# A change to a kernel

A Trainium2 kernel in Tile. Each change is traced through the code before it is run; then its result is given, and at the end why.

## The inputs

From the reference program:

~~~python
kernel_name = 'mk_recurrent_d1_jaxref_r4_487fc5'
def setup_inputs(seed: int=0):
    np.random.seed(seed)
    _w = jnp.asarray
    def _L0_attn_setup():
        import jax, jax.numpy as jnp
        import numpy as np
        HIDDEN = 512
        KEY = 512
        EPS = 1e-05
        key = jax.random.key(seed)
        k1, k2, k3 = jax.random.split(key, 3)
        B, S = (4, 512)
        x = jax.random.normal(k1, (B, S, HIDDEN), dtype=jnp.float32)
        bq = 1.0 / np.sqrt(HIDDEN)
        qkv = jax.random.uniform(k2, (HIDDEN, KEY * 3), minval=-bq, maxval=bq, dtype=jnp.float32)
        bo = 1.0 / np.sqrt(KEY)
        o_proj = jax.random.uniform(k3, (KEY, HIDDEN), minval=-bo, maxval=bo, dtype=jnp.float32)
        gamma = jnp.ones((HIDDEN,), dtype=jnp.float32)
        beta = jnp.zeros((HIDDEN,), dtype=jnp.float32)
        return {'x': x, 'qkv': qkv, 'o_proj': o_proj, 'gamma': gamma, 'beta': beta}
    _L0_attn_in = _L0_attn_setup()
    def _L0_ffn_setup():
        import jax, jax.numpy as jnp
        import numpy as np
        E, TOP_K, D, H = (8, 2, 512, 352)
        B, S = (2, 512)
        key = jax.random.key(seed)
        ks = jax.random.split(key, 8)
        x = jax.random.normal(ks[0], (B, S, D), dtype=jnp.float32)
        gate_w = jax.random.normal(ks[1], (E, D), dtype=jnp.float32) * (1.0 / np.sqrt(D))
        gate_b = jax.random.normal(ks[2], (E,), dtype=jnp.float32) * 0.01
        bias = jnp.zeros((E,), dtype=jnp.float32)
        w1 = jax.random.normal(ks[3], (E, H, D), dtype=jnp.float32) * (1.0 / np.sqrt(D))
        b1 = jax.random.normal(ks[4], (E, H), dtype=jnp.float32) * 0.01
        w2 = jax.random.normal(ks[5], (E, D, H), dtype=jnp.float32) * (1.0 / np.sqrt(H))
        b2 = jax.random.normal(ks[6], (E, D), dtype=jnp.float32) * 0.01
        return {'x': x, 'gate_w': gate_w, 'gate_b': gate_b, 'bias': bias, 'w1': w1, 'b1': b1, 'w2': w2, 'b2': b2}
    _L0_ffn_in = _L0_ffn_setup()
    _d = {'L0_attn_x': _L0_attn_in['x'], 'L0_attn_qkv': _L0_attn_in['qkv'], 'L0_attn_o_proj': _L0_attn_in['o_proj'], 'L0_attn_gamma': _L0_attn_in['gamma'], 'L0_attn_beta': _L0_attn_in['beta'], 'L0_ffn_gate_w': _L0_ffn_in['gate_w'], 'L0_ffn_gate_b': _L0_ffn_in['gate_b'], 'L0_ffn_bias': _L0_ffn_in['bias'], 'L0_ffn_w1': _L0_ffn_in['w1'], 'L0_ffn_b1': _L0_ffn_in['b1'], 'L0_ffn_w2': _L0_ffn_in['w2'], 'L0_ffn_b2': _L0_ffn_in['b2']}
    _x0 = _d['L0_attn_x']
    _d['L0_attn_x'] = jax.random.normal(jax.random.fold_in(jax.random.key(seed), 1), (2, 2048, 512), dtype=_x0.dtype)
    del _x0
    return _d
~~~

## The kernel

This version passes the check below. Parts that the changes do not touch are left out, as marked.

~~~python
import math
from contextlib import ExitStack
import concourse.bass as bass
import concourse.tile as tile
from concourse import mybir
from concourse.bass import ts
from concourse.masks import make_identity
from concourse._compat import with_exitstack
F32 = mybir.dt.float32
BF16 = mybir.dt.bfloat16
I32 = mybir.dt.int32
U16 = mybir.dt.uint16
AF = mybir.ActivationFunctionType
ALU = mybir.AluOpType
AX = mybir.AxisListType
PSUM = bass.MemoryType.PSUM
DRAM = bass.MemoryType.DRAM
P = 128
# ... lines 19 to 37 left out
):
    nc = tc.nc
    B, S, D = x.shape
    E, _, H = w1_t.shape
    KEY = o_proj.shape[0]
    NT = B * S // P
    BT = 4
    TB = BT * P
    NB = NT // BT
    NBB = S // TB
    ND = D // P
# ... lines 49 to 52 left out
    HALF = P // 2
    FULL = -((E * (P - 1) - 2 * NT * P) // P)
    NS = -(-((2 * NT * P + E * (HALF - 1)) // HALF) // 2)
# ... lines 56 to 60 left out
    dram = ctx.enter_context(tc.tile_pool(name="dram", bufs=1, space=DRAM))
    ZW = 2 * D + 32
    zu_d = dram.tile([NT * P, ZW], U16, name="zu_d")
    y_d = dram.tile([NS * P, D], F32, name="y_d")
    kt_d = [dram.tile([P, ND, TB], F32, name=f"kt_d{b}") for b in range(NB)]
    qt_d = [dram.tile([P, ND, TB], F32, name=f"qt_d{b}") for b in range(NB)]
    v_d = [dram.tile([P, BT, D], F32, name=f"v_d{b}") for b in range(NB)]
    zu_rows = zu_d.rearrange("(n p) d -> p n d", p=P)
    y_rows = y_d.rearrange("(n p) d -> p n d", p=P)
    const = ctx.enter_context(tc.tile_pool(name="const", bufs=1))
    ident = const.tile([P, P], F32, name="ident")
    make_identity(nc, ident)
    gam = const.tile([P, ND], F32, name="gam")
    bet = const.tile([P, ND], F32, name="bet")
    posi = [const.tile([P, NT], I32, name=f"posi{k}") for k in range(2)]
    share = [const.tile([P, 1, NT], F32, name=f"share{k}") for k in range(2)]
    toki = const.tile([P, NSP], I32, name="toki")
    eidi = const.tile([P, NJ], I32, name="eidi")
    b1sel = const.tile([P, NH, NJ], F32, name="b1sel")
    xscale = const.tile([P, NT], F32, name="xscale")
    xshift = const.tile([P, NT], F32, name="xshift")
    def rstd_of(pool, v, n, tag):
        def small(t):
            return pool.tile([P, BT, n], F32, name=f"{t}_{tag}", tag=f"{t}_{tag}")
# ... lines 85 to 89 left out
        nc.vector.tensor_tensor(c, r, r, ALU.mult)
        nc.vector.tensor_tensor(c, c, v, ALU.mult)
        nc.vector.tensor_scalar(c, c, -0.5, 1.5, ALU.mult, ALU.add)
        rr = small("rr")
        nc.vector.tensor_tensor(rr, r, c, ALU.mult)
# ... lines 95 to 97 left out
    right = lambda st, **k: st.enter_context(tc.tile_pool(side="right", **k))
    psum = lambda st, **k: st.enter_context(tc.tile_pool(space=PSUM, **k))
    kp = right(stage_a, name="kp", bufs=BT)
    mp = right(stage_a, name="mp", bufs=1)
    stg = right(stage_a, name="stg", bufs=4)
    ps_p = psum(stage_a, name="ps_p", bufs=ND)
    wqk = mp.tile([P, ND, D], F32, name="wqk")
    wvo = mp.tile([P, ND, D], F32, name="wvo")
    norm_a = ExitStack()
    xp = right(norm_a, name="xp", bufs=2)
    zp = right(norm_a, name="zp", bufs=BT)
    ztp = right(norm_a, name="ztp", bufs=1)
    zup = right(norm_a, name="zup", bufs=3)
    sm = right(norm_a, name="sm", bufs=2)
    fp = right(norm_a, name="fp", bufs=1)
    ps_t = psum(norm_a, name="ps_t", bufs=2)
    ps_g = psum(norm_a, name="ps_g", bufs=1)
    zus = [zup.tile([P, ZW], U16, name=f"zu_{i}", tag=f"zu_{i}", bufs=1) for i in range(BT)]
    for zu in zus:
        nc.gpsimd.memset(zu[:, 2 * D :], 0)
    xin = {}
    def load(b):
        xt = xp.tile([P, BT, D], F32, name=f"x_{b}", tag="x")
        for t in range(BT):
# ... lines 122 to 133 stand in the diff
        nc.sync.dma_start(out=gw[:, :, :E], in_=gate_wt.rearrange("(c p) e -> p c e", p=P))
        for c, (h0, hn) in enumerate(HCH):
            nc.sync.dma_start(out=b1s[:hn, c, :], in_=b1_t[h0 : h0 + hn, :])
        nc.sync.dma_start(out=gb[:, :, 0], in_=gate_b.to_broadcast([P, E]))
        nc.sync.dma_start(out=gbias[:, :, 0], in_=gate_bias.to_broadcast([P, E]))
    w1 = []
    def load_w1(e):
        if e == 0:
            w1p = wp.enter_context(tc.tile_pool(name="w1p", bufs=1, reuse_waits="tile"))
            w1.append(w1p.tile([P, E, ND, H], F32, name="w1"))
        nc.sync.dma_start(
# ... lines 145 to 149 left out
    parts = [raw.tile([P, NK, D], F32, name=f"w_{i}", tag=f"w_{i}") for i in range(4)]
    def load_raw(c, pair):
        for i, queue in zip(pair, (nc.sync, nc.scalar)):
            cuts = (0, P, D) if c == 0 and i == 0 else (0, D)
            for at in (slice(*cut) for cut in zip(cuts, cuts[1:])):
                queue.dma_start(out=parts[i][:, c, at], in_=srcs[i][ts(c, P), at])
    def fold(dst, lhs, rhs, scale):
        pws = [ps_p.tile([P, D], F32, name=f"pw_{r}", tag="pp") for r in range(ND)]
        for c in range(NK):
            for r in range(ND):
                nc.tensor.matmul(
                    pws[r], lhsT=lhs[:, c, ts(r, P)], rhs=rhs[:, c, :],
                    start=(c == 0), stop=(c == NK - 1),
# ... lines 163 to 169 stand in the diff
    def norm(b):
        norm_stats(b)
        norm_rows(b)
    def norm_stats(b):
        xt = xin[b]
        mv = sm.tile([P, BT, 2], F32, name=f"mv_{b}", tag="mv")
        for t in range(BT):
            st = sm.tile([P, 6], F32, name=f"st_{b}_{t}", tag="st")
            nc.vector.bn_stats(st, xt[:, t, :])
            nc.vector.bn_aggr(mv[:, t, :], st)
        va = sm.tile([P, BT, 2], F32, name=f"va_{b}", tag="va")
        nc.vector.tensor_scalar(va[:, :, 0:1], mv[:, :, 1:2], EPS, None, ALU.add)
        nc.vector.tensor_scalar(
            va[:, :, 1:2], mv[:, :, 1:2], 1.0 + EPS, EPS * EPS, ALU.mult, ALU.add
        )
        stats[b] = mv, va, rstd_of(sm, va, 2, "a")
    def norm_rows(b):
        xt = xin.pop(b)
        mv, va, rs = stats.pop(b)
        zs = []
        for t in range(BT):
            z = zp.tile([P, D], F32, name=f"z_{b}_{t}", tag="z")
            nc.vector.tensor_scalar(
                z, xt[:, t, :], mv[:, t, 0:1], rs[:, t, 1:2], ALU.subtract, ALU.mult
            )
            zs.append(z)
        ratio = sm.tile([P, BT, 1], F32, name=f"ratio_{b}", tag="ratio", bufs=4)
        nc.vector.tensor_tensor(ratio, va[:, :, 1:2], rs[:, :, 1:2], ALU.mult)
        nc.vector.tensor_tensor(ratio, ratio, rs[:, :, 0:1], ALU.mult)
        nc.vector.tensor_copy(xscale[:, ts(b, BT)], rs[:, :, 0])
        nc.vector.scalar_tensor_tensor(
            xshift[:, ts(b, BT)], mv[:, :, 0], -1.0, rs[:, :, 0], ALU.mult, ALU.mult
        )
        ratios[b] = ratio
        for t in range(BT):
            zu = zus[t]
            nc.gpsimd.tensor_copy(
                zu[:, : 2 * D].rearrange("p (h d) -> p h d", h=2),
                zs[t].bitcast(U16).rearrange("p (d h) -> p h d", h=2),
            )
            nc.gpsimd.tensor_copy(zu[:, 2 * D : 2 * D + 2], ratio[:, t, :].bitcast(U16))
            if b >= BY_TE:
                zuT = zup.tile([P, 2 * ND, P], U16, name=f"zuT_{b}_{t}", tag="zuT", bufs=BT + 2)
                nc.sync.dma_start_transpose(out=zuT, in_=zu[:, : 2 * D])
                zuts[b, t] = zuT
            nc.sync.dma_start(out=zu_rows[:, b * BT + t, :], in_=zu)
# ... lines 216 to 218 left out
    def keys(b):
        zs = zs_of.pop(b)
        zT = ztp.tile([P, ND, TB], F32, name=f"zT_{b}", tag="zT")
        kT = kp.tile([P, ND, TB], F32, name=f"kT_{b}", tag="kT")
        if b < BY_TE:
            for c in range(ND):
                pt = ps_t.tile([P, TB], F32, name=f"pz_{b}_{c}", tag="pt")
                for t in range(BT):
                    nc.tensor.transpose(pt[:, ts(t, P)], zs[t][:, ts(c, P)], ident)
                nc.scalar.copy(zT[:, c, :], pt)
# ... lines 229 to 254 left out
    def keep_scores(b):
# ... lines 256 to 261 left out
        sums = sm.tile([P, E, BT], F32, name=f"sums_{b}", tag="sums")
# ... lines 263 to 271 left out
        po = ps_p.tile([P, TB], F32, name=f"pj_{b}_{u}", tag="pp")
# ... lines 273 to 288 left out
    HD = D // 2
    wsums, ksums = {}, {}
    def weight_sums(w, name):
        s = wsums[name] = fp.tile([P, 4, ND // 2, HD], F32, name=f"s_{name}")
        a11, a12, a21, a22 = (w[:, 2 * j : 2 * j + 2, ts(i, HD)] for i in range(2) for j in range(2))
# ... lines 294 to 297 left out
    def key_sums(b):
        s = ksums[b] = fp.tile([P, 4, ND // 2, HD], F32, name=f"t_{b}", tag="t", bufs=2)
        b11, b12, b21, b22 = (
# ... lines 301 to 307 left out
    def seven_products(b, of_q):
        w, s, t = wqk if of_q else wvo, wsums["q" if of_q else "v"], ksums[b]
        a11, a12, a21, a22 = (w[:, 2 * j : 2 * j + 2, ts(i, HD)] for i in range(2) for j in range(2))
        b11, b12, b21, b22 = (
# ... lines 312 to 315 left out
        def made(x, y):
            pool, kind = (ps_t, "pt") if turn_of[0] % 3 == 2 else (ps_p, "pp")
            turn_of[0] += 1
            ps = pool.tile([P, 2, HD], F32, name=f"p7_{tag}_{turn_of[0]}", tag=kind)
            for r in range(2):
                for c in range(2):
                    lhs, rhs = (x, y) if of_q else (y, x)
                    nc.tensor.matmul(
                        ps[:, r, :], lhsT=lhs[:, c, ts(r, P)], rhs=rhs[:, c, :],
                        start=(c == 0), stop=(c == 1),
                    )
            return ps
        def place(i, j):
            g, c = (i, j) if of_q else (j, i)
            return outs[g][:, :, ts(c, HD)]
        c11, c12, c21, c22 = (place(i, j) for i in range(2) for j in range(2))
        def add(out, x, y):
            nc.vector.tensor_tensor(out, x, y, ALU.add)
# ... lines 334 to 343 left out
        p5 = made(s[:, 0], t[:, 0])
# ... lines 345 to 355 left out
    GROUP = 8
    def route():
        with ExitStack() as rt:
            rp = rt.enter_context(tc.tile_pool(name="rp", bufs=1))
            hot = rt.enter_context(tc.tile_pool(name="hot", bufs=2))
# ... lines 361 to 436 left out
            count = rp.tile([P, E, 1], F32, name="count")
# ... lines 438 to 446 left out
            halves = rp.tile([P, 2, E, 1], F32, name="halves")
# ... lines 448 to 462 left out
            first = rp.tile([P, 2, E, 1], F32, name="first")
# ... lines 464 to 468 left out
            end = rp.tile([P, E, 1], F32, name="end")
# ... lines 470 to 484 left out
            def invert():
                at, which, k, t0 = groups.pop()
# ... lines 487 to 491 left out
            for k, oh in enumerate((oh1, oh2)):
# ... lines 493 to 503 left out
                for t0 in range(0, NT, GROUP):
                    def along(v, n):
                        return v[:, t0 : t0 + GROUP].unsqueeze(2).to_broadcast([P, GROUP, n])
                    at = hot.tile([P, GROUP, P], BF16, name=f"at_{k}_{t0}", tag="at")
# ... lines 508 to 569 left out
    STEP = 6
    ROUTE = 22
    LAST = len(units) - ROUTE - 1
    put(1, keep_scores, 0)
    for b in range(1, NB):
        at = LAST - 5 - STEP * (NB - 1 - b) if b > 1 else 1
# ... lines 576 to 604 left out
    def pieces():
# ... lines 606 to 616 left out
    projected = pieces()
    for i in range(LAST + 1):
        next(projected)
        for f, args in between.pop(i, []):
            f(*args)
# ... lines 622 to 625 left out
    w2 = w2p.tile([P, E, NH, D], F32, name="w2")
# ... lines 627 to 638 left out
    def gather(i):
        xs = xsp.tile([P, ZW], U16, name=f"xs_{i}", tag="xs")
        nc.gpsimd.indirect_dma_start(
            out=xs, out_offset=None, in_=zu_d,
            in_offset=bass.IndirectOffsetOnAxis(ap=toki[:, i : i + 1], axis=0),
        )
        xss[i] = xs
    w2_left = list(range(E))
    done = LAST
    for n in route():
        for _ in range(n):
            unit(*units.pop(0))
            done += 1
            for f, args in between.pop(done, []):
                f(*args)
            if not between and w2_left:
                load_w2(w2_left.pop(0))
    att = ctx.enter_context(ExitStack())
    aks, aqs, avs = {}, {}, {}
    def fetch(store, pool, src, name, tag):
        def part(b, c):
            if c == 0:
                store[b] = pool().tile([P, src[b].shape[1], src[b].shape[2]], F32, name=f"{name}_{b}", tag=tag)
            nc.sync.dma_start(out=store[b][:, c, :], in_=src[b][:, c, :])
        return part
    def fetch_q(n, c):
        b, t = divmod(seq[2 * n] // 2, BT // 2)
        if c == 0:
            aqs[seq[2 * n] // 2] = qp2.tile([P, ND, 2 * P], F32, name=f"q2_{n}", tag="qT")
        half = slice(c * ND // 2, (c + 1) * ND // 2)
        nc.sync.dma_start(
            out=aqs[seq[2 * n] // 2][:, half, :], in_=qt_d[b][:, half, ts(t, 2 * P)]
        )
    assert B == 2 and NBB == 4
    seq = [t for t in reversed(range(NBB * BT))]
    seq += [NBB * BT + t for t in (8, 9, 0, 1, 6, 7, 2, 3, 4, 5, 10, 11, 12, 13, 14, 15)]
# ... lines 675 to 681 stand in the diff
    DOWN = 3
    xtp = st.enter_context(tc.tile_pool(name="xtp", bufs=2))
    hp = st.enter_context(tc.tile_pool(name="hp", bufs=2))
    yp = st.enter_context(tc.tile_pool(name="yp", bufs=3))
    htp = st.enter_context(tc.tile_pool(name="htp", bufs=1))
    hus = []
    for i in range(NHU):
        hu = htp.tile([P, 2, NH * P], U16, name=f"hu_{i}", tag=f"hu_{i}")
        nc.gpsimd.memset(hu[:, :, H:], 0)
        nc.gpsimd.memset(hu[:, 1, H : H + 1], 0x3F80)
        hus.append(hu)
    xhs, xts, phs, huTs, hts, experts = {}, {}, {}, {}, {}, {}
    def turn(i):
        xh = xtp.tile([P, 2 * ND, P], U16, name=f"xhT_{i}", tag="xhT", bufs=3)
        nc.sync.dma_start_transpose(out=xh, in_=xss[i][:, : 2 * D])
        xhs[i] = xh
    def join(i):
        xT = xtp.tile([P, ND, P], F32, name=f"xT_{i}", tag="xT")
        nc.vector.tensor_copy(
            xT.bitcast(U16).rearrange("p c (t h) -> p c t h", h=2),
            xhs.pop(i).rearrange("p (h c) t -> p c t h", h=2),
        )
        xts[i] = xT
    def places(i):
        if i < FULL:
            return [(slice(0, P), i)]
        return [(slice(k * HALF, (k + 1) * HALF), 2 * i - FULL + k) for k in range(2)]
    def expert(j, engine):
        return nc.values_load(
            eidi[0:1, j : j + 1], engines=[engine], min_val=0, max_val=E - 1,
            skip_runtime_bounds_check_because="a sum of E comparisons, the first of them true, less one",
        )
    def copy_w1(i):
        if i >= FULL:
            ev = expert(places(i)[1][1], mybir.EngineType.Activation)
            nc.scalar.copy(w1c, w1[0][:, bass.ds(ev, 1), :, :].rearrange("p o c h -> p (o c) h"))
    def copy_w2(i):
        if i >= FULL:
            ev = expert(places(i)[1][1], mybir.EngineType.DVE)
            for rows, c in ((P, slice(0, NH - 1)), (HL + 1, slice(NH - 1, NH))):
                nc.vector.tensor_copy(
                    w2c[:rows, c, :],
                    w2[:rows, bass.ds(ev, 1), c, :].rearrange("p o c d -> p (o c) d"),
                )
    def up(i):
        ev = experts[i] = expert(places(i)[0][1], mybir.EngineType.PE)
        xT = xts.pop(i)
        ph = ps_a.tile([P, TB], F32, name=f"ph_{i}", tag="a")[:, :H]
        for c in range(ND):
            rhs = [w1[0][:, bass.ds(ev, 1), c, :].rearrange("p o h -> p (o h)")]
            rhs += [w1c[:, c, :] for _ in places(i)[1:]]
            for k, (at, _) in enumerate(places(i)):
                nc.tensor.matmul(
                    ph[at, :], lhsT=xT[:, c, at], rhs=rhs[k],
# ... lines 736 to 738 left out
    def turn_h(i):
        h = hp.tile([P, H], F32, name=f"h_{i}", tag="h")
        nc.scalar.mul(h, phs.pop(i), xss.pop(i)[:, 2 * D : 2 * D + 2].bitcast(F32))
        hu = hus[i % NHU]
        nc.gpsimd.tensor_copy(
            hu[:, :, :H], h.bitcast(U16).rearrange("p (d h) -> p h d", h=2)
        )
        huT = hp.tile([P, 2 * NH, P], U16, name=f"huT_{i}", tag="huT", bufs=3)
        nc.sync.dma_start_transpose(out=huT, in_=hu.rearrange("p h d -> p (h d)"))
        huTs[i] = huT
    def join_h(i):
        ht = hp.tile([P, NH, P], F32, name=f"ht_{i}", tag="ht", bufs=3)
        nc.vector.tensor_copy(
            ht.bitcast(U16).rearrange("p c (t h) -> p c t h", h=2),
            huTs.pop(i).rearrange("p (h c) t -> p c t h", h=2),
        )
        for c, (h0, hn) in enumerate(HCH):
            for at, j in places(i):
                nc.scalar.activation(
                    ht[:hn, c, at], ht[:hn, c, at], AF.Silu, bias=b1sel[:hn, c, j : j + 1]
                )
        hts[i] = ht
    def down(i):
        ht = hts.pop(i)
        ev = experts.pop(i)
        py = ps_b.tile([P, D], F32, name=f"py_{i}", tag="b")
        for c, (_, hn) in enumerate(HCH):
            k = hn + 1 if c == NH - 1 else hn
            rhs = [w2[:k, bass.ds(ev, 1), c, :].rearrange("p o d -> p (o d)")]
            rhs += [w2c[:k, c, :] for _ in places(i)[1:]]
            for n, (at, _) in enumerate(places(i)):
                nc.tensor.matmul(
                    py[at, :], lhsT=ht[:k, c, at], rhs=rhs[n],
# ... lines 772 to 774 left out
    def keep_y(i):
        y = yp.tile([P, D], F32, name=f"y_{i}", tag="y")
        nc.vector.tensor_copy(y, pys.pop(i))
        nc.sync.dma_start(out=y_rows[:, i, :], in_=y)
    pys = {}
    def experts_step(i):
        def at(f, k):
            if 0 <= i + k < NS:
                f(i + k)
        at(copy_w2, -DOWN)
        at(keep_y, -DOWN - 1)
        if i >= 0:
            at(gather, FIRST)
        at(turn, 3)
        at(join, 1)
        at(join_h, -2)
        at(up, 0)
        at(turn_h, 0)
        at(copy_w1, 1)
# ... lines 794 to 802 stand in the diff
        ps = ps_a.tile([P, TB], F32, name=f"ps_{s}_{j}", tag="a")
        for c in range(ND):
            nc.tensor.matmul(
                ps[:, :w], lhsT=aqs[seq[s] // 2][:, c, ts(t % 2, P)], rhs=aks[first + j][:, c, :w],
                start=(c == 0), stop=(c == ND - 1),
# ... lines 808 to 824 stand in the diff
            unit(*units.pop(0))
# ... lines 826 to 831 stand in the diff
    wcp = right(st, name="wcp", bufs=1)
    w1c = wcp.tile([P, ND, H], F32, name="w1c")
    w2c = wcp.tile([P, NH, D], F32, name="w2c")
    keep = sm.tile([P, P], F32, name="keep", tag="keep", bufs=1)
    nc.gpsimd.memset(keep, HUGE)
    nc.gpsimd.affine_select(
        out=keep, in_=keep, compare_op=ALU.is_ge, fill=-HUGE,
        base=0, pattern=[[-1, P]], channel_multiplier=1,
    )
    for i in range(NS):
        experts_step(i)
# ... lines 843 to 900 stand in the diff
        product(po, s, 0, place_keys(s), slice(0, D))
        outs[s] = po
    def place_keys(s):
        return place(s)[1] + 1 + (place(s)[0] - place(s)[2]) * BT
    def product(dst, s, k0, k1, cols, start=True):
        first = place(s)[2]
        for k in range(k0, k1):
            nc.tensor.matmul(
                dst, lhsT=turned[s][:, ts(k, P)], rhs=avs[first + k // BT][:, k % BT, cols],
# ... lines 910 to 939 stand in the diff
            (2, s2, s1, a11, ALU.subtract), (4, s4, a12, s2, ALU.subtract),
        ):
            nc.vector.tensor_tensor(dst, x1, x2, op_)
            for b in blocks:
                if i > 1:
                    combine_v(b, (i,))
        combos[s] = m, a11, a12, a22, s1, s2, a21, s4
    def chain(dst, a, v, stop=True):
        n = a.shape[1]
        for k in range(n):
# ... lines 950 to 952 left out
    def vt(s, i):
        return lambda k: avts[place(s)[2] + k // 2][:, k % 2, i, :]
    def raw(s, half, cols):
        return lambda k: avs[place(s)[2] + k // 2][:, 2 * (k % 2) + half, cols]
    def bank(s, name):
        return ps_b.tile([P, D], F32, name=f"{name}_{s}", tag="b")
    def half_d(s, name):
        return cp.tile([P, D // 2], F32, name=f"{name}_{s}", tag=name)
    def add(out, a, b):
        nc.vector.tensor_tensor(out, a, b, ALU.add)
    def values_first(s):
        m, a11, a12, *_ = combos[s]
        p12, p1 = bank(s, "p12"), half_d(s, "p1")
        o1 = op.tile([P, D], F32, name=f"o_{s}", tag="o", bufs=4)
        chain(p12[:, LO], a11, raw(s, 0, LO))
        chain(p12[:, HI], a12, raw(s, 1, LO), stop=False)
        product(p12[:, HI], s, 2 * m, place_keys(s), LO, start=False)
        nc.scalar.copy(p1, p12[:, LO])
        add(o1[:, LO], p12[:, HI], p1)
        if s in AHEAD:
            emit_ahead(s, o1, LO)
        seven[s] = p1, o1
    def values_next(s):
        _, _, _, _, s1, _, s3, _ = combos[s]
        p57 = bank(s, "p57")
        chain(p57[:, LO], s1, vt(s, 0))
        chain(p57[:, HI], s3, vt(s, 2))
        seven[s] += (p57,)
    def values_end(s, meanwhile=()):
        m, _, _, a22, _, s2, _, s4 = combos.pop(s)
        p1, o1, p57 = seven.pop(s)
        u2, u3 = half_d(s, "u2"), half_d(s, "u3")
        o2 = op.tile([P, D], F32, name=f"o_{s + 1}", tag="o", bufs=4)
        k1, k2 = place_keys(s), place_keys(s + 1)
        p64, p03 = bank(s, "p64"), bank(s, "p03")
        chain(p64[:, LO], s2, vt(s, 1))
        add(u2, p64[:, LO], p1)
        add(u3, p57[:, HI], u2)
        add(o2[:, HI], p57[:, LO], u3)
        add(u2, p57[:, LO], u2)
        product(p03[:, LO], s + 1, 2 * m, k2, HI)
        chain(p03[:, HI], s4, raw(s, 1, HI), stop=False)
        product(p03[:, HI], s, 2 * m, k1, HI, start=False)
        add(o1[:, HI], p03[:, HI], u2)
        if s in AHEAD:
            emit_ahead(s, o1, HI)
        add(o2[:, HI], p03[:, LO], o2[:, HI])
        if s in AHEAD:
            emit_ahead(s + 1, o2, HI)
        for f in meanwhile:
            f()
        if s in AHEAD:
            gated(u3, u3, s + 1, LO)
            add(gates[s + 1][0][:, LO], u3, gates[s + 1][0][:, LO])
        chain(p64[:, HI], a22, vt(s, 3), stop=False)
        product(p64[:, HI], s + 1, 2 * m, k2, LO, start=False)
        if s in AHEAD:
            emit_ahead(s + 1, o2, LO, p64[:, HI])
        else:
            add(o2[:, LO], p64[:, HI], u3)
# ... lines 1013 to 1044 stand in the diff
        n = seq[s]
        o = outs[s] if s // 2 in FAST else op.tile([P, D], F32, name=f"o_{s}", tag="o", bufs=4)
        nc.scalar.activation(
            o, outs[s], AF.Identity, scale=sums[s], bias=xshift[:, n : n + 1]
        )
        nc.vector.scalar_tensor_tensor(
            o, gates[s][0], xscale[:, n : n + 1], o, ALU.mult, ALU.add
        )
        outs[s] = o
    def emit(s):
        xt, g = gates.pop(s)
        o = outs.pop(s)
        nc.gpsimd.tensor_tensor(o, o, g, ALU.mult)
        nc.gpsimd.tensor_tensor(o, o, xt, ALU.add)
        nc.sync.dma_start(out=ob[:, seq[s], :], in_=o)
    AHEAD = range(NT - 2, NT)
# ... lines 1061 to 1067 stand in the diff
            xt, g, xshift[:, n : n + 1], xt, ALU.mult, ALU.add
        )
    def gated(out, a, s, cols):
        nc.vector.scalar_tensor_tensor(
            out, a, sums[s], gates[s][1][:, cols], ALU.mult, ALU.mult
        )
    def emit_ahead(s, o, cols, attention=None):
        xt, _ = gates[s]
        gated(o[:, cols], o[:, cols] if attention is None else attention, s, cols)
# ... lines 1077 to 1089 stand in the diff
            f(b, c)
# ... lines 1091 to 1100 stand in the diff
                if s == k + wait:
                    attended(k)
                if s == k + wait + 1:
                    emit(k)
# ... lines 1105 to 1137 stand in the diff
        elif fast and s == NT - 1:
# ... lines 1139 to 1146 stand in the diff
        elif fast:
            values_end(s - 3)
        elif 0 <= s - 2 < NT:
            values(s - 2)
            if s - 1 < NT and by_te(s - 1):
                turn_p(s - 1)
# ... lines 1153 to 1162 stand in the diff
    a = {k: np.asarray(v) for k, v in i.items()}
    cols = lambda v: v.reshape(-1, P).T
    laid = {
        "x": a["L0_attn_x"],
        "qkv_t": a["L0_attn_qkv"].T,
        "o_proj": a["L0_attn_o_proj"],
        "gamma": cols(a["L0_attn_gamma"]),
        "beta": cols(a["L0_attn_beta"]),
        "gate_wt": a["L0_ffn_gate_w"].T,
        "gate_b": a["L0_ffn_gate_b"][None],
        "gate_bias": a["L0_ffn_bias"][None],
# ... lines 1174 to 1179 left out
def kernel(**inputs):
# ... lines 1181 to 1183 left out
    arrays, args = {}, []
    for name, a in _layouts(inputs).items():
        arrays[f"in_{name}_dram"] = a
        args.append(
            nc.dram_tensor(
                f"in_{name}_dram", a.shape, mybir.dt.from_np(a.dtype), kind="ExternalInput"
            ).ap()
        )
    shape = arrays["in_x_dram"].shape
    args.append(nc.dram_tensor("out_0_dram", shape, F32, kind="ExternalOutput").ap())
    with tile.TileContext(nc) as tc:
        gated_attention_moe(tc, *args)
    r = _run(nc, [arrays], core_ids=[0])
    return r.results[0]["out_0_dram"]
~~~

## The check

Each version is built for the chip and then run in the instruction-level simulator with its race detector on. The run must end, and the outputs must be finite and agree with the reference within bounds. A version can fail by a data race, a semaphore race, a deadlock, NaN or inf, wrong values, a read of memory that it has not written, or a refusal by the build. The simulator fills memory that was never written with NaN and refuses most reads of bytes that still belong to an earlier tile. Tile gives a tile its slot at its first write; tiles of one tag take their slots in the order in which the code first writes them, while other ready work may be reordered; a deadlock over slots is found when the kernel is built.

## Change 1, to the kernel above

~~~diff
--- before.py
+++ after.py
@@ -122,12 +122,12 @@
             nc.sync.dma_start(out=xt[:, t, :], in_=xb[:, b * BT + t, :])
         xin[b] = xt
     GW = P // ND
-    gw = const.tile([P, ND, GW], F32, name="gw")
+    gw = mp.tile([P, ND, GW], F32, name="gw")
     nc.vector.memset(gw, 0.0)
     b1s = const.tile([P, NH, E], F32, name="b1s")
     nc.vector.memset(b1s, 0.0)
-    gb = const.tile([P, E, 1], F32, name="gb")
-    gbias = const.tile([P, E, 1], F32, name="gbias")
+    gb = mp.tile([P, E, 1], F32, name="gb")
+    gbias = mp.tile([P, E, 1], F32, name="gbias")
     def load_small():
         nc.sync.dma_start(out=gam, in_=gamma)
         nc.sync.dma_start(out=bet, in_=beta)
@@ -163,7 +163,7 @@
                 )
         for r in range(ND):
             nc.scalar.mul(dst[:, r, :], pws[r], scale)
-    sc = const.tile([P, E, NT], F32, name="sc")
+    sc = mp.tile([P, E, NT], F32, name="sc")
     kts, zts, ratios, zs_of, zuts, pgs = {}, {}, {}, {}, {}, {}
     BY_TE = 1
     stats = {}
@@ -675,7 +675,7 @@
     assert all(seq[s] // 2 == seq[s + 1] // 2 for s in range(0, NT, 2))
     fetch_k = fetch(aks, lambda: kp2, kt_d, "k2", "kT")
     fetch_v = fetch(avs, lambda: vp, v_d, "v2", "v")
-    NQ = 3
+    NQ = 2
     early = [(fetch_k, b, c) for b in range(NBB) for c in range(ND)]
     early += [(fetch_q, n, c) for n in range(NQ) for c in range(2)]
     NHU = 4
@@ -794,9 +794,27 @@
         at(down, -DOWN)
     widths, scored, halves, turned, sums, gates, outs = {}, {}, {}, {}, {}, {}, {}
     OUT = 4
+    FAST = (0, 1, 2, 3, 13, 14, 15)
     def place(s):
         b, t = divmod(seq[s], BT)
         return b, t, b - b % NBB
+    def begin_scores(s):
+        b, t, first = place(s)
+        widths[s] = [TB] * (b - first) + [(t + 1) * P]
+        mx = sm.tile([P, NBB], F32, name=f"mx_{s}", tag="mx")
+        nm = sm.tile([P, 1], F32, name=f"nm_{s}", tag="nm")
+        scored[s] = mx, nm, []
+    def room(s):
+        longest = max(
+            (place(k)[0] - place(k)[2]) * TB + (place(k)[1] + 1) * P for k in range(s % 4, NT, 4)
+        )
+        turned[s] = tp.tile([P, longest], F32, name=f"pT_{s}", tag=f"pT{s % 4}", bufs=1)
+    def maximum(s, src, at):
+        mx, _, pieces = scored[s]
+        nc.vector.tensor_reduce(mx[:, len(pieces) : len(pieces) + 1], src, AX.X, ALU.max)
+        pieces.append((src, at))
+    def direct(s):
+        return range(2 if s // 2 in FAST else 0, len(widths[s]))
     def chunk_scores(s, j):
         b, t, first = place(s)
         w = widths[s][j]
@@ -808,17 +826,68 @@
             )
         if first + j == b:
             nc.vector.tensor_tensor(ps[:, w - P : w], ps[:, w - P : w], keep, ALU.min)
-        nc.vector.tensor_reduce(scored[s][0][:, j : j + 1], ps[:, :w], AX.X, ALU.max)
-        scored[s][2].append(ps)
-    def begin_scores(s):
-        b, t, first = place(s)
-        widths[s] = [TB] * (b - first) + [(t + 1) * P]
-        mx = sm.tile([P, NBB], F32, name=f"mx_{s}", tag="mx")
-        nm = sm.tile([P, 1], F32, name=f"nm_{s}", tag="nm")
-        scored[s] = mx, nm, []
+        maximum(s, ps[:, :w], j * TB)
+    kds = slice(0, ND // 2), slice(ND // 2, ND)
+    qsums, bsums = {}, {}
+    def query_sums(s, engine):
+        q = qsums[s] = sq.tile([P, 4, ND // 2, P], F32, name=f"sq_{s}", tag="sq")
+        (a11, a12), (a21, a22) = (
+            [aqs[seq[s] // 2][:, d, ts(seq[s + i] % 2, P)] for d in kds] for i in range(2)
+        )
+        engine.tensor_tensor(q[:, 0], a21, a22, ALU.add)
+        engine.tensor_tensor(q[:, 1], q[:, 0], a11, ALU.subtract)
+        engine.tensor_tensor(q[:, 2], a11, a21, ALU.subtract)
+        engine.tensor_tensor(q[:, 3], a12, q[:, 1], ALU.subtract)
+    def block_sums(first):
+        k = bsums[first] = kt.tile([P, 4, ND // 2, TB], F32, name=f"tk_{first}", tag="tk")
+        (b11, b12), (b21, b22) = ([aks[first + j][:, d, :] for j in range(2)] for d in kds)
+        nc.vector.tensor_tensor(k[:, 0], b12, b11, ALU.subtract)
+        nc.vector.tensor_tensor(k[:, 1], b22, k[:, 0], ALU.subtract)
+        nc.gpsimd.tensor_tensor(k[:, 2], b22, b12, ALU.subtract)
+        nc.vector.tensor_tensor(k[:, 3], b21, k[:, 1], ALU.subtract)
+    def fast_scores(s, pools, meanwhile=()):
+        first = place(s)[2]
+        (a11, a12), (a21, a22) = (
+            [aqs[seq[s] // 2][:, d, ts(seq[s + i] % 2, P)] for d in kds] for i in range(2)
+        )
+        (b11, b12), (b21, b22) = ([aks[first + j][:, d, :] for j in range(2)] for d in kds)
+        q, k = qsums.pop(s), bsums[first]
+        (c11, c12), (c21, c22) = ([turned[s + i][:, ts(j, TB)] for j in range(2)] for i in range(2))
+        meanwhile = list(meanwhile)
+        count = [0]
+        def made(x, y):
+            pool, tag = pools[count[0] % len(pools)]
+            count[0] += 1
+            ps = pool.tile([P, TB], F32, name=f"p7_{s}_{count[0]}", tag=tag)
+            for c in range(ND // 2):
+                nc.tensor.matmul(
+                    ps, lhsT=x[:, c], rhs=y[:, c], start=(c == 0), stop=(c == ND // 2 - 1)
+                )
+            return ps
+        def add(out, x, y):
+            nc.vector.tensor_tensor(out, x, y, ALU.add)
+        def others(n):
+            while meanwhile and n:
+                f, *args = meanwhile.pop(0)
+                f(*args)
+                n -= 1
+        nc.scalar.copy(c11, made(a11, b11))
+        p2 = made(a12, b21)
+        add(c12, made(q[:, 1], k[:, 1]), c11)
+        add(c11, p2, c11)
+        add(c21, made(q[:, 2], k[:, 2]), c12)
+        p5 = made(q[:, 0], k[:, 0])
+        add(c22, p5, c21)
+        add(c12, p5, c12)
+        others(1)
+        add(c12, made(q[:, 3], b22), c12)
+        others(1)
+        add(c21, made(a22, k[:, 3]), c21)
+        maximum(s, turned[s][:, : 2 * TB], 0)
+        others(len(meanwhile))
     def end_scores(s):
-        mx, nm, _ = scored[s]
-        nc.vector.tensor_reduce(nm, mx[:, : len(widths[s])], AX.X, ALU.max, negate=True)
+        mx, nm, pieces = scored[s]
+        nc.vector.tensor_reduce(nm, mx[:, : len(pieces)], AX.X, ALU.max, negate=True)
     for i in range(-5, 0):
         experts_step(i)
         for _ in range(min(2, len(units) - 1) if i < -1 else len(units)):
@@ -826,6 +895,7 @@
     stage_a.close()
     kp2 = right(att, name="kp2", bufs=NBB)
     qp2 = right(att, name="qp2", bufs=NQ)
+    sq = right(att, name="sq", bufs=1)
     ps_b = psum(att, name="ps_b", bufs=3)
     ps_a = psum(att, name="ps_a", bufs=5)
     sm = right(att, name="sm2", bufs=4)
@@ -843,58 +913,57 @@
         if i >= 8 and i % 2 == 0 and early:
             f, b, c = early.pop(0)
             f(b, c)
-    begin_scores(0)
-    for j in range(len(widths[0])):
+            if not early:
+                query_sums(0, nc.gpsimd)
+    for s in range(2):
+        begin_scores(s)
+    for j in direct(0):
         chunk_scores(0, j)
     for i in range(NS, NS + DOWN + 2):
         experts_step(i)
-        if i == NS + DOWN - 1:
-            end_scores(0)
     st.close()
     wp.close()
     left = lambda **k: att.enter_context(tc.tile_pool(reuse_waits="tile", **k))
-    pp = left(name="pp", bufs=3)
+    kt = left(name="kt", bufs=1)
     php = left(name="php", bufs=3)
-    tp = left(name="tp", bufs=3)
+    tp = left(name="tp", bufs=1)
     vp = left(name="vp2", bufs=NBB)
     cp = left(name="cp", bufs=1)
     op = left(name="op", bufs=2)
     def exponentials(s):
-        _, nm, chunks = scored.pop(s)
+        _, nm, pieces = scored.pop(s)
         rs = sm.tile([P, NBB], F32, name=f"rs_{s}", tag="rs")
-        sums[s], halves[s] = rs, []
-        for j, w in enumerate(widths[s]):
-            pr = pp.tile([P, TB], F32, name=f"pr_{s}_{j}", tag="pr")
+        sums[s], halves[s] = rs[:, : len(pieces)], []
+        for j, (src, at) in enumerate(pieces):
+            end = at + src.shape[1]
             nc.scalar.activation(
-                pr[:, :w], chunks[j][:, :w], AF.Exp, bias=nm, accum_out=rs[:, j : j + 1]
+                turned[s][:, at:end], src, AF.Exp, bias=nm, accum_out=rs[:, j : j + 1]
             )
             if by_te(s):
-                halves[s].append(pr)
                 continue
-            pu = php.tile([P, 2 * TB], U16, name=f"pu_{s}_{j}", tag="pu")
-            nc.gpsimd.tensor_copy(
-                pu[:, : 2 * w].rearrange("p (h d) -> p h d", h=2),
-                pr[:, :w].bitcast(U16).rearrange("p (d h) -> p h d", h=2),
-            )
-            puT = php.tile([P, 2 * BT, P], U16, name=f"puT_{s}_{j}", tag="puT", bufs=5)
-            nc.sync.dma_start_transpose(out=puT[:, : 2 * w // P, :], in_=pu[:, : 2 * w])
-            halves[s].append(puT)
+            for k in range(at, end, TB):
+                w = min(end - k, TB)
+                pu = php.tile([P, 2 * TB], U16, name=f"pu_{s}_{k}", tag="pu")
+                nc.gpsimd.tensor_copy(
+                    pu[:, : 2 * w].rearrange("p (h d) -> p h d", h=2),
+                    turned[s][:, k : k + w].bitcast(U16).rearrange("p (d h) -> p h d", h=2),
+                )
+                puT = php.tile([P, 2 * BT, P], U16, name=f"puT_{s}_{k}", tag="puT", bufs=5)
+                nc.sync.dma_start_transpose(out=puT[:, : 2 * w // P, :], in_=pu[:, : 2 * w])
+                halves[s].append((puT, k, w))
     def by_te(s):
         return sum(widths[s]) <= 3 * P
     def turn_p(s):
         n = sum(widths[s])
         pt = ps_a.tile([P, TB], F32, name=f"pt_{s}", tag="a")
         for k in range(n // P):
-            nc.tensor.transpose(pt[:, ts(k, P)], halves[s][0][:, ts(k, P)], ident)
-        turned[s] = tp.tile([P, NBB * TB], F32, name=f"pT_{s}", tag="pT")
+            nc.tensor.transpose(pt[:, ts(k, P)], turned[s][:, ts(k, P)], ident)
         nc.scalar.copy(turned[s][:, :n], pt[:, :n])
-    def join_p(s, j):
-        w = widths[s][j]
-        if j == 0:
-            turned[s] = tp.tile([P, NBB * TB], F32, name=f"pT_{s}", tag="pT")
+    def join_p(s):
+        puT, k, w = halves[s].pop(0)
         nc.vector.tensor_copy(
-            turned[s][:, j * TB : j * TB + w].bitcast(U16).rearrange("p (i t h) -> p i t h", t=P, h=2),
-            halves[s][j][:, : 2 * w // P, :].rearrange("p (h i) t -> p i t h", h=2),
+            turned[s][:, k : k + w].bitcast(U16).rearrange("p (i t h) -> p i t h", t=P, h=2),
+            puT[:, : 2 * w // P, :].rearrange("p (h i) t -> p i t h", h=2),
         )
     def values(s):
         po = ps_b.tile([P, D], F32, name=f"po_{s}", tag="b")
@@ -910,30 +979,26 @@
                 start=(start and k == k0), stop=(k == k1 - 1),
             )
     LO, HI = slice(0, D // 2), slice(D // 2, D)
-    FAST = (0, 1, 2, 3, 13, 14, 15)
+    MOST = 2 * (NBB - 1)
     avts, combos, seven = {}, {}, {}
     def combine_v(b, parts=(1, 2, 3, 4)):
-        n = 1 if b % NBB == NBB - 1 else 2
-        v = avs[b].rearrange("p (i h) d -> p i h d", h=2)[:, :n]
+        v = avs[b].rearrange("p (i h) d -> p i h d", h=2)
         if 1 in parts:
-            avts[b] = cp.tile(
-                [P, n, 4, D // 2], F32, name=f"vT_{b}", tag=f"vT{n}", bufs=(1 if n == 1 else NBB - 1)
-            )
+            avts[b] = cp.tile([P, 2, 4, D // 2], F32, name=f"vT_{b}", tag="vT", bufs=NBB - 1)
         t1, t2, t3, t4 = (avts[b][:, :, i, :] for i in range(4))
         b11, b12, b21, b22 = (v[:, :, h, c] for h in range(2) for c in (LO, HI))
         for i, dst, x1, x2 in (1, t1, b12, b11), (2, t2, b22, t1), (3, t3, b22, b12), (4, t4, b21, t2):
             if i in parts:
                 nc.vector.tensor_tensor(dst, x1, x2, ALU.subtract)
     def combine_p(s, blocks=()):
-        m = min(place_keys(s), place_keys(s + 1)) // 2
-        assert m < 2 * NBB
+        m = min(min(place_keys(s), place_keys(s + 1)) // 2, MOST)
         a1, a2 = (
             turned[s + i][:, : 2 * m * P].rearrange("p (k h q) -> p k h q", h=2, q=P)
             for i in range(2)
         )
         a11, a12, a21, a22 = a1[:, :, 0], a1[:, :, 1], a2[:, :, 0], a2[:, :, 1]
         s1, s2, s4 = (
-            cp.tile([P, 2 * NBB - 1, P], F32, name=f"s{i}_{s}", tag=f"s{i}")[:, :m] for i in (1, 2, 4)
+            cp.tile([P, MOST, P], F32, name=f"s{i}_{s}", tag=f"s{i}")[:, :m] for i in (1, 2, 4)
         )
         for i, dst, x1, x2, op_ in (
             (1, s1, a21, a22, ALU.add), (3, a21, a11, a21, ALU.subtract),
@@ -1013,32 +1078,31 @@
         outs[s], outs[s + 1] = o1, o2
     def divisor(s):
         ri = sm.tile([P, 1], F32, name=f"ri_{s}", tag="ri")
-        nc.vector.tensor_reduce(ri, sums[s][:, : len(widths[s])], AX.X, ALU.add)
+        nc.vector.tensor_reduce(ri, sums[s], AX.X, ALU.add)
         nc.vector.reciprocal(ri, ri)
         sums[s] = ri
     def fetch_inputs(s):
         n = seq[s]
-        xt = op.tile([P, D], F32, name=f"xo_{s}", tag="xo", bufs=5)
+        xt = op.tile([P, D], F32, name=f"xo_{s}", tag="xo", bufs=4)
         nc.sync.dma_start(out=xt, in_=xb[:, n, :])
         gates[s] = [xt]
     rows = {}
     def gather_y(s):
-        n = seq[s]
-        for k in range(2):
-            y = op.tile([P, D], F32, name=f"yg{k}_{s}", tag=f"yg{k}")
-            nc.gpsimd.indirect_dma_start(
-                out=y, out_offset=None, in_=y_d,
-                in_offset=bass.IndirectOffsetOnAxis(ap=posi[k][:, n : n + 1], axis=0),
-            )
-            rows[s, k] = y
+        rows[s] = [op.tile([P, 2, D], F32, name=f"yg0_{s}", tag="yg0")]
+        for i in range(2):
+            rows[s].append(op.tile([P, D], F32, name=f"yg1_{s + i}", tag="yg1"))
+            n = seq[s + i]
+            for k, y in enumerate((rows[s][0][:, i, :], rows[s][-1])):
+                nc.gpsimd.indirect_dma_start(
+                    out=y, out_offset=None, in_=y_d,
+                    in_offset=bass.IndirectOffsetOnAxis(ap=posi[k][:, n : n + 1], axis=0),
+                )
     def gate(s):
-        g = op.tile([P, 2, D], F32, name=f"g_{s}", tag="g", bufs=2)
-        for i in range(2):
+        g, *ys = rows.pop(s)
+        for i, y in enumerate(ys):
             w = [share[k][:, 0, seq[s + i] : seq[s + i] + 1] for k in range(2)]
-            nc.vector.tensor_scalar(g[:, i, :], rows.pop((s + i, 0)), w[0], None, ALU.mult)
-            nc.vector.scalar_tensor_tensor(
-                g[:, i, :], rows.pop((s + i, 1)), w[1], g[:, i, :], ALU.mult, ALU.add
-            )
+            nc.vector.tensor_scalar(g[:, i, :], g[:, i, :], w[0], None, ALU.mult)
+            nc.vector.scalar_tensor_tensor(g[:, i, :], y, w[1], g[:, i, :], ALU.mult, ALU.add)
             gates[s + i].append(g[:, i, :])
         nc.scalar.activation(g, g, AF.Silu)
     def attended(s):
@@ -1061,7 +1125,7 @@
     def make_ahead(s):
         xt, g = gates[s]
         n = seq[s]
-        w = op.tile([P, D], F32, name=f"w_{s}", tag="w", bufs=1)
+        w = op.tile([P, D], F32, name=f"w_{s}", tag="yg1")
         nc.vector.tensor_scalar(w, g, xscale[:, n : n + 1], 1.0, ALU.mult, ALU.add)
         nc.vector.tensor_tensor(xt, xt, w, ALU.mult)
         nc.vector.scalar_tensor_tensor(
@@ -1077,13 +1141,13 @@
         add(o[:, cols], o[:, cols], xt[:, cols])
         nc.sync.dma_start(out=ob[:, seq[s], cols], in_=o[:, cols])
     K = NBB
-    parts_b = [(0, fetch_v, 0), (0, fetch_v, 1), (1, fetch_v, 2), (1, fetch_v, 3),
+    parts_b = [(0, fetch_v, 0), (0, fetch_v, 1), (0, fetch_v, 2), (0, fetch_v, 3),
                (4, fetch_k, K + 2), (6, fetch_v, K + 2), (8, fetch_k, K + 1), (10, fetch_v, K + 1),
                (12, fetch_k, K), (14, fetch_v, K), (20, fetch_k, K + 3), (22, fetch_v, K + 3)]
     parts_b = [(s, f, b, c) for s, f, b in parts_b for c in range(ND)]
     parts_b += [(2 * n - 2 * NQ + 2, fetch_q, n, c) for n in range(NQ, NT // 2) for c in range(2)]
     parts_b.sort(key=lambda part: part[0])
-    combine = {20: K, 22: K + 1, 26: K + 2, 29: K + 3}
+    combine = {20: K, 22: K + 1, 26: K + 2}
     def fetch_parts(s, most):
         while parts_b and most and parts_b[0][0] <= s:
             _, f, b, c = parts_b.pop(0)
@@ -1091,10 +1155,15 @@
             most -= 1
     for s in range(NT + OUT + 2):
         fast = s // 2 - 1 in FAST
-        if s < NT and s:
-            begin_scores(s)
-        if s == 1:
-            fetch_parts(s, 2 * ND)
+        pair = (s, s + 1) if s // 2 in FAST else (s,)
+        if s < NT and (s % 2 == 0 or len(pair) == 1):
+            for k in pair:
+                if s:
+                    begin_scores(k)
+                room(k)
+        if s == 0:
+            fetch_parts(s, NBB * ND)
+            block_sums(0)
         for k in range(NT):
             if k not in AHEAD:
                 wait = 4 - k % 2 if k // 2 in FAST else 3
@@ -1105,33 +1174,62 @@
         for k in range(NT):
             if s == (NT - 1 if k in AHEAD else k + 2 - k % 2 if k // 2 in FAST else k + 1):
                 fetch_inputs(k)
+        if s == NT - 1:
+            gather_y(NT - 2)
         joins = []
-        if 0 <= s - 1 < NT - 1 and not by_te(s - 1):
-            joins = [(join_p, s - 1, j) for j in range(len(widths[s - 1]))]
-        if s < NT:
-            for j in range(len(widths[s])):
-                if s:
-                    chunk_scores(s, j)
-                if joins:
-                    f, *args = joins.pop(0)
-                    f(*args)
-                if s == 2 and j:
-                    for b in (0, 1) if j == 1 else (j,):
-                        combine_v(b, (1,))
+        for k in () if s == 1 else (0, 1) if s == 2 else (s - 1,):
+            if 0 <= k < NT - 1 and not by_te(k):
+                joins += [(join_p, k)] * len(halves[k])
+        chunks = []
+        if s < NT and s != 1:
+            chunks = [(k, j) for k in ((1,) if s == 0 else (s,)) for j in direct(k)]
+        if s == 0:
+            for k, j in chunks:
+                chunk_scores(k, j)
+            chunks = []
+        if s < NT and s % 2 == 0 and len(pair) == 2:
+            pools = [(ps_b, "b")] * (NBB - 1) + [(ps_a, "a")] if s == 0 else [(ps_a, "a")]
+            fast_scores(s, pools, [joins.pop(0) for _ in joins[:2]])
+        for k, j in chunks:
+            chunk_scores(k, j)
+            if joins:
+                f, *args = joins.pop(0)
+                f(*args)
+            if s == 3:
+                for b in range(2 * (j - 2), min(2 * (j - 1), NBB - 1)):
+                    combine_v(b, (1,))
         for f, *args in joins:
             f(*args)
-        if s < NT and s:
+        if s < NT and s != 1:
             end_scores(s)
-        if fast and s % 2 == 0 and s < NT:
-            combine_p(s - 2, range(NBB) if s == 2 else ())
+        if s == 3:
+            combine_p(0, range(NBB - 1))
+        elif fast and s % 2 == 0 and 2 < s < NT:
+            combine_p(s - 2)
         if 0 <= s - 1 < NT:
             divisor(s - 1)
         if s < NT:
-            exponentials(s)
-            fetch_parts(s, 4 if s else 2 * ND)
+            if s != 1:
+                exponentials(s)
+            if s % 2 == 0 and len(pair) == 2:
+                maximum(s + 1, turned[s + 1][:, : 2 * TB], 0)
+            if s == 0:
+                end_scores(1)
+                exponentials(1)
+            fetch_parts(s, 4)
             if s in combine:
                 combine_v(combine[s])
-        if fast and s % 2 == 0:
+            if s == 17:
+                block_sums(K)
+            if s % 2 and s // 2 + 1 in FAST:
+                query_sums(s + 1, nc.vector)
+        if s == 2:
+            pass
+        elif s == 3:
+            values_first(0)
+            values_next(0)
+            values_end(0)
+        elif fast and s % 2 == 0:
             values_first(s - 2)
             if s != NT - 2:
                 values_next(s - 2)
@@ -1139,8 +1237,7 @@
             values_next(s - 3)
             gate(s - 1)
             values_end(
-                s - 3,
-                [lambda j=j: join_p(s, j) for j in range(len(widths[s]))] + [lambda: combine_p(s - 1)],
+                s - 3, [lambda: join_p(s)] * len(halves[s]) + [lambda: combine_p(s - 1)]
             )
             for k in AHEAD:
                 make_ahead(k)
@@ -1153,10 +1250,9 @@
         for k in range(0, NT - 2, 2):
             if s == (k + 2 if k + 2 in AHEAD else k + 3):
                 gate(k)
-        for k in range(0, NT, 2):
-            if s == (k if k in AHEAD else k + 1):
+        for k in range(0, NT - 2, 2):
+            if s == k + 1:
                 gather_y(k)
-                gather_y(k + 1)
     att.close()
 def _layouts(i):
     import numpy as np
~~~

### Trace

**Step 1, the hunks.**
- `gw`, `gb`, `gbias`, `sc` move from `const` to `mp` (right, closed with `stage_a`).
- `NQ` 3→2: `qp2` slots, the `early` list, fetch times.
- `FAST` and `begin_scores` move up; new `room` (tags `pT0..pT3`, one slot each), `maximum`, `direct`.
- `query_sums` (`sq`), `block_sums` (`kt`) and `fast_scores` (PSUM tags `b`/`a`, writes `turned`).
- Head: `query_sums(0)`, `begin_scores` for 0 and 1, direct chunks of 0.
- `exponentials` writes `turned`; `turn_p` and `join_p` work in place.
- `MOST` = 6; `vT` and `s1,s2,s4` shrink.
- `xo` 5→4; `yg0` becomes a pair tile that serves as `g`; `w` takes tag `yg1`.
- Main loop: pair 0 scored at s=0, its values at s=3, gathers moved.

**Step 2, moved constants.** Could `sc` or `gb` be read after release? `stage_a.close()` follows the loop over `route()` and the `experts_step(-5..-1)` loop. The printed code after it names none of the four. Their left-out readers sit in scoring and routing, before the close.

**Step 3, space in the attention phase (bytes per partition).**
Right: `kp2` 4×8192=32768, `qp2` 2×4096=8192, `sq` 4096, `sm2` about 512 plus `keep` 512, together 46080.
Left: `kt` 16384; `php` 3×2048+5×2048=16384; `tp` with longest 2048, 1920, 1920, 2048 floats = 31744; `vp` 32768; `cp` 3×8192+3×3072+3×1024=36864; `op` 8192+8192+8192+4096=28672. Sum 162816.
`const`: 512+64+256+256+toki about 288+320+960+256+96, about 3008.
Total about 211904 against about 208 KiB. It fits by about 1 KiB. `NSP` and any left-out constant tile are unseen. Against the passing version, growth is 3584 on the left, 0 on the right and −1600 in `const`, so +1984.

**Step 4, algebra of `fast_scores`.** q0=a21+a22, q1=q0−a11, q2=a11−a21, q3=a12−q1; k0=b12−b11, k1=b22−k0, k2=b22−b12, k3=b21−k1. c11=P1; c12=q1k1+P1; c11+=P2; c21=q2k2+c12; c22=P5+c21; c12+=P5, then +q3b22; c21+=a22k3. These are the Winograd forms with the last product's sign inside k3. Each overwritten term is read first: c12 is added into c21 before P5 enters c12. Shapes: lhsT [128,128], rhs [128,512], output one bank. GpSimd touches only SBUF, and each VectorE add has one PSUM input.

**Step 5, who feeds it.** `early` has 16+4=20 entries, popped at i=8,10,…,46. The last pop fires `query_sums(0)` after both `fetch_q` parts of n=0. `block_sums(0)` reads `aks[0]`, `aks[1]`, loaded by then. For later pairs `fetch_q` n has time 2n−2. n=3 has time 4, but four `fetch_k` parts precede it and `most` is 4. Is it late for `query_sums(6)` at s=5? At s=5 `fetch_parts(s, 4)` pops both parts and stands before `query_sums`. n=13 comes at s=24, used at 25. n+2 takes the slot of n, last used at 2n+1, so two slots suffice. `block_sums(K)` at s=17 follows K and K+1, and its slot is free since s=6.

**Step 6, s=0 PSUM.** Tag `a` holds chunks 0_2, 0_3, 1_2, 1_3, leaving one of five. The pools give P1,P2,P6 to `b`, P7 to `a`, and P5,P3,P4 to `b` again, each freed by its copy or add. Both `exponentials` then release the four. Pieces number three per tile, within `mx`'s four columns. At s=2 pair tiles use only `a`, with no old chunk held.

**Step 7, maxima and sums.** Tile 1: two chunks, then `maximum(s + 1, ...)`, then `end_scores(1)`. Tile 3: the maximum at the end of s=2, chunks at s=3, then `end_scores(3)`. `exponentials` runs in piece order with its own column. In place, scores are overwritten only after the maximum reads them. Diagonal chunks of fast tiles have j≥2, so `keep` still masks.

**Step 8, `puT` slots.** s=0 makes eight transposes over five slots, and the first joins come at s=2. Is there a cycle? Transpose 6 needs join 1. Join 1 needs transpose 1 and the GpSimd copy of its own columns of `turned[0]`. That copy needs only a `pu` slot, and the first three are unused. The sums and matmuls of pair 2, ahead of join 1, need nothing from transpose 6. The wait chain ends. Two joins run inside `fast_scores(2)`, six outside.

**Step 9, `turned`.** Pair k is last read by `values_end` at k+3, and the same tags are written at k+4. Pair 0 is read at s=3 and replaced at s=4; ordinary tiles end at k+2. `turn_p` transposes into PSUM before copying back over its source.

**Step 10, combined values.** m: pair 0 min(7,6)=6, pair 4 5, pair 6 4, pair 26 5, pair 30 min(7,6)=6. The remainder `product(2*m, keys)` is never empty (12..13 for s=3, 10..11 for s=26). Six chain steps reach blocks 0 to 2 only, which have `vT`. At s=3, j=2 combines blocks 0,1 and j=3 block 2, before `combine_p(0, range(3))`. The fourth block's removed combination has no reader.

**Step 11, output tiles.** `gather_y(k)` runs at k+1, and `gate(k)` at k+3 precedes `gather_y(k+2)`, so two `yg1` suffice. A pair's `yg0` lives until the emits at the start of k+5; `gather_y(k+4)` stands at the end of k+5. At s=31, emits of 26 and 27 precede `gather_y(30)`; `gate(28)` ran at 30. `w_30`, `w_31` come after `gate(30)` has read both `yg1`. `xo`: pairs k and k+2 give four, and the next fetch follows the emits; at s=31 it holds 28 to 31. `gate` needs `gates` entries, made by k+2 or earlier in s=31.

**Step 12, tail.** s=31 joins tile 30 in the loop, tile 31 inside `values_end(28)`, then `combine_p(30)`. s=32 and 33 finish pair 30. PSUM `b` at s=3 holds p57, p64 and p03 once p12 is drained, which is three.

**Step 13, weighing.** No order, slot or value fault was followed to a failure. The riskiest new access is the in-place reuse of `turned` over single slots, closed by `values_end` at k+3 before `room` at k+4. The remaining doubt is the roughly 1 KiB of space with some constants unseen. The forecast is a pass.

Verdict before the run: it passes the check (chance of passing: 84 in 100).

### Result

The version passed the check.

## Why change 1 passed

A near version deadlocked:

~~~text
DeadlockException: Deadlock detected!
Tile yg0_30_6985 (needed by I-6989, InstDMACopy from kernel.py::1096) is waiting for a slot of tag 'yg0' of pool 'op' (bufs=2); all of that tag's slots are held by yg0_26_6629, yg0_28_6854.
If the tiles on a line above must be live at the same time, raise bufs= for their tag or give some of them another tag.
  line 1288, in kernel: with tile.TileContext(nc) as tc:
~~~

From that version to this one:

~~~diff
--- before.py
+++ after.py
@@ -1142,5 +1142,5 @@
         nc.sync.dma_start(out=ob[:, seq[s], cols], in_=o[:, cols])
     K = NBB
-    parts_b = [(0, fetch_v, 0), (0, fetch_v, 1), (1, fetch_v, 2), (1, fetch_v, 3),
+    parts_b = [(0, fetch_v, 0), (0, fetch_v, 1), (0, fetch_v, 2), (0, fetch_v, 3),
                (4, fetch_k, K + 2), (6, fetch_v, K + 2), (8, fetch_k, K + 1), (10, fetch_v, K + 1),
                (12, fetch_k, K), (14, fetch_v, K), (20, fetch_k, K + 3), (22, fetch_v, K + 3)]
@@ -1175,4 +1175,6 @@
             if s == (NT - 1 if k in AHEAD else k + 2 - k % 2 if k // 2 in FAST else k + 1):
                 fetch_inputs(k)
+        if s == NT - 1:
+            gather_y(NT - 2)
         joins = []
         for k in () if s == 1 else (0, 1) if s == 2 else (s - 1,):
@@ -1249,6 +1251,6 @@
             if s == (k + 2 if k + 2 in AHEAD else k + 3):
                 gate(k)
-        for k in range(0, NT, 2):
-            if s == (k if k in AHEAD else k + 1):
+        for k in range(0, NT - 2, 2):
+            if s == k + 1:
                 gather_y(k)
     att.close()
~~~

The tightest place is the last pair's gather. `yg0_…` is now the gate itself, so it lives until `emit` multiplies by `g`. Pool `op` gives the tag two slots. Tiles 26 and 27 are both emitted at s=31, since `wait = 4 - k % 2` and emission is at `k + wait + 1`. Pair 28 is gathered at s=29 and still needed. Every ordinary pair k is gathered at k+1, after the emits that free pair k-4. The last pair was the exception in the near version.

The near version wrote `if s == (k if k in AHEAD else k + 1)`, so `gather_y(30)` came at the end of s=30, one turn before those emits. The message names exactly this: `yg0_30` waits while `yg0_26` and `yg0_28` hold both slots. The emits' `nc.gpsimd.tensor_tensor` calls stand behind that gather in program order. They share its issuing engine, likely what closes the circle; the message does not name that edge.

Now `if s == NT - 1: gather_y(NT - 2)` stands after the emit loop and before `gate(s - 1)`, and the late loop stops at `NT - 2`. The rule, from the code and the message: when all of a tag's slots are held, one slot's last reader must be able to run before the tag's next first write.

On a chip. No chip run of this version is shown, and a pass in the simulator leaves that open.

The trace in hindsight. Step 11 decided it: "At s=31, emits of 26 and 27 precede `gather_y(30)`", with the yg0 lifetime to k+5 recounted correctly. Step 3's sums recount to 211904 bytes of about 208 KiB and a growth of 1984, but rested on unseen constants; the pass settles that the space fits. Step 8's slot chain, eight transposes over five slots, is settled too as far as the build's deadlock check goes. Step 13 ranked the reuse of `turned` as riskiest, while the near version broke at the `yg0` slots that step 11 had closed.

To carry over. When a gathered tile is reused in place as a later operand, recount its slots up to that operand's last reader, and check separately any last pair whose gather is issued earlier than the regular schedule.
